# A change to a kernel

A Trainium2 kernel in raw Bass. Each change is traced through the code before it is run; then its result is given, and at the end why.

## The inputs

From the reference program:

~~~python
kernel_name = 'mk_seq_postln_d2_jaxref_r8_9afc93'
~~~

The reference program's inputs, by name, type and shape:

~~~text
L0_attn_hidden_states: float32 [4, 512, 256]
L0_attn_w_qkv: float32 [256, 768]
L0_attn_b_qkv: float32 [768]
L0_attn_w_out: float32 [256, 256]
L0_attn_b_out: float32 [256]
L0_ffn_amp_w: float32 [256, 256]
L0_ffn_amp_b: float32 [256]
L0_ffn_ph_w: float32 [256, 256]
L0_ffn_ph_b: float32 [256]
L0_ffn_ent_w: float32 [2, 256, 1024]
L0_ffn_ent_b: float32 [2, 1024]
L0_ffn_ent_pw: float32 [2, 1024, 256]
L0_ffn_ent_pb: float32 [2, 256]
L0_ffn_path_w: float32 [2, 2, 256, 256]
L0_ffn_path_b: float32 [2, 2, 256]
L0_ffn_phase: float32 [2, 2, 256]
L0_ffn_ln3_g: float32 [2, 256]
L0_ffn_ln3_b: float32 [2, 256]
L0_ffn_ln4_g: float32 [2, 256]
L0_ffn_ln4_b: float32 [2, 256]
L1_attn_cos: float32 [512, 16]
L1_attn_sin: float32 [512, 16]
L1_attn_Wq: float32 [256, 256]
L1_attn_Wk: float32 [256, 256]
L1_attn_Wv: float32 [256, 256]
L1_attn_Wo: float32 [256, 256]
L1_ffn_W1: float32 [6, 1024, 256]
L1_ffn_B1: float32 [6, 1024]
L1_ffn_W2: float32 [6, 256, 1024]
L1_ffn_B2: float32 [6, 256]
L1_ffn_LN_G: float32 [5, 256]
L1_ffn_LN_B: float32 [5, 256]
~~~

## The kernel

This version passes the check below. Parts that the changes do not touch are left out, as marked.

~~~python
from contextlib import ExitStack
import math
import numpy as np
import concourse.bass as bass
from concourse import mybir
ALU = mybir.AluOpType
ACT = mybir.ActivationFunctionType
F32 = mybir.dt.float32
F32R = mybir.dt.float32r
I32 = mybir.dt.int32
P = 128
B, S, D = 4, 512, 256
RT = S // P
KC = D // P
NT = B * RT
H, DH = 16, 16
PAIRS = H // 2
SLOT = 64
# ... lines 19 to 23 left out
FC = HID // P
# ... lines 25 to 31 left out
B_COL = G_COL + (BLOCKS - 1) * KC
# ... lines 33 to 130 left out
def put(nc, name, offset, column, shape, dt=F32, partitions=P):
    return nc.alloc_sbuf_tensor_at(name, [partitions, *shape], dt, offset=offset + 4 * column).ap()
def sems(stack, nc, names, of=""):
    return {n: stack.enter_context(nc.semaphore(of + n)) for n in names.split()}
def build(nc, A, out):
    g = Shared()
    top = ExitStack()
    with top:
        g.ps = top.enter_context(nc.psum_tensor("ps", [P, 8, 512], F32))
# ... lines 140 to 160 left out
        g.half = g.x_b.rearrange("p (b n) d -> p b (n d)", b=B).rearrange("p b (c s) -> p b c s", c=KC)
# ... lines 162 to 175 left out
        g.wave = sems(top, nc, "v_warm a_trig v_turns v_h a_hh v_gated g_zero v_c p_lin v_mv g_scale g_chain a_norm p_T a_th v_tl a_l1 v_l1 v_chain "
                      "v_scale v_mean a_root v_center g_eps", "wave_")
        g.second = sems(top, nc, "blocks_in b2_in g_ones p_unit a_exp a_v v_unit p_kv v_bd p_num v_att v_z p_attT a_atth v_attl "
                        "p_proj v_sum g_whole g_xa x3_out0 x3_out1 p_T a_xh v_xl a_w1 v_w1", "second_")
        g.feed = sems(top, nc, "p_T a_T v_T a_w v_w p_hid a_g v_gl p_out v_sum v_norm g_mul g_res g_bb "
# ... lines 181 to 194 left out
        g.small = place(top, nc, "small", 20 * D - 80)
# ... lines 196 to 231 left out
    for p, r, kind, arg in WORK_AT:
        if kind in PREVIOUS:
# ... lines 234 to 238 left out
    for p, r, kind, arg in {"first": FIRST_AT, "loop": (), "last": LAST_AT}[when]:
# ... lines 240 to 255 left out
class Uses:
    def __init__(self, before, per_entry, after):
        self.before, self.after = before, after
        self.lists = {when: per_entry(when) for when in ("first", "loop", "last")}
    def number(self, i, when, key):
        if when == "before":
            return self.before.index(key) + 1
        if when == "first":
            return len(self.before) + self.lists["first"].index(key) + 1
        start = len(self.before) + len(self.lists["first"])
        if when == "after":
            return start + (B - 2) * len(self.lists["loop"]) + len(self.lists["last"]) + self.after.index(key) + 1
        return (i - 1) * len(self.lists["loop"]) + start + self.lists[when].index(key) + 1
WORK = Uses([], lambda when: list(work_table(when).values()), [])
EXCHANGE = Uses([("neg", 0)], exchange_list, [("group", -1)])
def attention0(nc, A, g, top):
    ps, ident, ident_r, xn = g.ps, g.ident, g.ident_r, g.xn
    x_in, x_res = g.hs[:, 0, :, :], g.hs[:, 1, :, :]
    GROUPS = H // 4
    UH = H // 2
    UC = 3 * D // 2
    UP = UH // 2
    COLS = [S - P * i for i in range(RT)]
# ... lines 279 to 285 stand in the diff
    wqkv_l = put(nc, "wqkv_l", g.early, 6 * D, [KC, 3 * D], F32R)
    x_h = put(nc, "x_h", g.early, 12 * D, [KC, S], F32R)
    x_l = put(nc, "x_l", g.early, 16 * D, [KC, S], F32R)
    raw_path = put(nc, "raw_path", g.early, 0, [4, KC, D])
    raw_gate = put(nc, "raw_gate", g.early, 8 * D, [KC, 2 * D])
# ... lines 291 to 295 left out
    qkv = put(nc, "qkv", g.heads, 0, [RT, UC])
    q_stack = put(nc, "q_stack", g.heads, 6 * D, [UH, SLOT], F32R)
    k_stack = put(nc, "k_stack", g.keys, 0, [UH, SLOT], F32R)
    heads_T = g.heads_T
    wout_h = put(nc, "wout_h", g.small, HALF, [KC, D], F32R)
    wout_l = put(nc, "wout_l", g.small, HALF + 512, [KC, D], F32R)
    q_mask = put(nc, "q_mask", g.small, 1040, [S])
# ... lines 303 to 308 stand in the diff
    mod, ent_pb = g.x_a[:, 12:16, :], g.x_a[:, 8:10, :]
    ent_t = ([g.w2_raw[:, m, :] for m in range(MC0)],
             [(g.xn[:, 1, :, :], g.hs[:, 0, :, :])[m // 4][:, m % 4, :] for m in range(MC0)])
    raw_pw = (g.w1_raw[:, :, :].rearrange("p c (m d) -> p (c m) d", d=D), raw_pw1)
    raw_l1 = g.w2_raw[:, :, :].rearrange("p (n c) d -> p n c d", c=KC)
    mod_dram = nc.dram_tensor("wave_mod", (4 * D,), F32, kind="Internal").ap()
    out_T = put(nc, "out_T", g.small, 2864, [S])
    neg_max = put(nc, "neg_max", g.small, 3376, [P], F32R)
    top_score = g.top_score
    neg_rows = put(nc, "neg_rows", g.small, 3504, [2, P], F32R, 2 * RT)
    inv = put(nc, "inv", g.small, 0, [RT, 4])
    att = put(nc, "att", g.small, 3760, [RT, D])
    spare = att_h[:, :, :].rearrange("p a d -> p (a d)")
    stacks = ((q_stack, k_stack),
              (spare[:, 0:UH * SLOT].rearrange("p (h n) -> p h n", n=SLOT),
               spare[:, UH * SLOT:2 * UH * SLOT].rearrange("p (h n) -> p h n", n=SLOT)))
# ... lines 325 to 329 left out
    work, outputs, exchange = ps[:, 5, :], ps[:, 6, :], ps[:, 7, :]
    block = g.block = top.enter_context(nc.Block())
    def tile_number(i, half, t):
        return RT * (2 * i + half) + t
    def entries(eng, entry):
        entry(0, "first")
# ... lines 336 to 341 left out
        at = SG_COL + (st - 1) * KC + c
        return g.bias_col[:, at:at + 1]
    HEADS_DONE = WORK.number(B - 2, "loop", ("project", (3, RT - 1))) if B > 2 else 0
    def wait(eng, sem, count):
        if not isinstance(count, int) or count > 0:
            eng.wait_ge(sem, count)
    @block.sync
    def _(sp):
# ... lines 350 to 365 left out
        for name, at, n in (("L0_ffn_amp_b", 0, 2), ("L0_ffn_ph_b", 2, 2)):
            sp.dma_start(bias_rows[at:at + n, :],
                         A[name].rearrange("(c p) -> c p", p=P)).then_inc(s["small_in"], 16)
        for name, at, n in (("L0_ffn_ent_b", 4, 2 * MC0), ("L1_ffn_B1", 20, BLOCKS * FC),
                            ("L1_ffn_LN_G", G_COL, (BLOCKS - 1) * KC), ("L1_ffn_LN_B", B_COL, (BLOCKS - 1) * KC)):
# ... lines 371 to 386 left out
        def max_row(i, when, pair):
            sp.wait_ge(s["ex_read"], EXCHANGE.number(i, when, ("neg", pair)) + 1)
            p = pair % PAIRS
            for o in range(2):
                row = o * SLOT + 3 * DH
                sp.dma_start(heads_T[row:row + 1, p // UP, 0, p % UP, :].bitcast(F32).rearrange("o (t c) -> o t c", t=RT),
                             neg_rows[o * RT:(o + 1) * RT, p % 2, :].bitcast(F32)
                             ).then_inc(s[f"m_row{p % 2}"], 16)
        def entry(i, when):
# ... lines 396 to 398 left out
            for p in range(PAIRS):
                if p < PAIRS - 1 or when != "last":
                    max_row(i, when, p + 1)
                if p == 4 and when != "first":
                    sp.wait_ge(s["work_read"], WORK.number(i, when, ("out", 1)) + 1)
                    sp.dma_start(x_res, x_dram[:, i, :, :]).then_inc(s["xres_in"], 16)
                if p == 5 and when == "last":
                    sp.wait_ge(s["p_work"], WORK.number(i, when, ("entangle", (0, 1))))
                    for n, name in enumerate(("L1_attn_Wq", "L1_attn_Wk", "L1_attn_Wv", "L1_attn_Wo")):
                        sp.dma_start(raw_l1[:, n, :, :], A[name + "_T"].rearrange("(c p) n -> p c n", p=P)
                                     ).then_inc(s["l1_in"], 16)
        max_row(-1, "before", 0)
# ... lines 411 to 416 stand in the diff
        def heads_of(t):
            return qkv[:, t, :].rearrange("p (h c d) -> p h c d", h=UH, c=3)
        def rotate(i, when, half, t):
            n = tile_number(i, half, t)
            if when == "before":
                pool.wait_ge(s["first_v"], n + 1)
            else:
                pool.wait_ge(s["work_read"], WORK.number(i, when, ("project", (half, t))) + 1)
            wait(pool, s["g_rope"], n)
# ... lines 426 to 434 left out
            pool.tensor_tensor(r, by_cos, by_sin, ALU.add).then_inc(s["g_rope"], 1)
        def values(half, t):
            u = half % 2
            pool.tensor_copy(val[:, t, u * UH:(u + 1) * UH, 0:DH], heads_of(t)[:, :, 2, :]
                             ).then_inc(s["g_val"], 1)
        def select(i, p, r):
            pool.wait_ge(s["a_exp"], 2 * ((i * PAIRS + p) * RT + r + 1))
            diagonal = probs[:, p % 2, :, OFF[J_ORDER[r]]:OFF[J_ORDER[r]] + P]
            pool.affine_select(diagonal, diagonal, [[0, 2], [1, P]], ALU.is_ge, 0.0, base=0,
                               channel_multiplier=-1).then_inc(s["g_sel"], 1)
        def stack_low(i, half, t):
            pool.wait_ge(s["a_stack"], tile_number(i, half, t) + 1)
# ... lines 447 to 449 left out
            pool.tensor_tensor(k_stack[:, :, 2 * DH:3 * DH], heads[:, :, 1, :],
                            k_stack[:, :, 0:DH].bitcast(F32), ALU.subtract).then_inc(s["stack_low"], 1)
        def keep(b, t, last=False):
            if t == 0:
                if last:
                    pool.wait_ge(s["work_read"], WORK.number(B - 1, "last", ("offset", 2)) + 1)
                pool.wait_ge(s["v_norm"], b + 2)
# ... lines 457 to 459 left out
            if t == RT - 1:
                ins.then_inc(s["g_x1"], 1)
# ... lines 462 to 467 left out
        def entry(i, when):
            table = work_table(when)
            for p in range(PAIRS):
                for r in range(RT):
# ... lines 472 to 477 left out
                    for half, t in VALUES_AT.get((p, r), ()):
                        if of_entry(when, half):
                            if t == 0:
                                wait(pool, s["p_out"], i * GROUPS + (half - 1) * GROUPS // 2)
# ... lines 482 to 489 left out
        for t in range(RT):
            if t == 2:
                pool.wait_ge(s["wsplit_h"], 3)
                pool.tensor_tensor(wout_l[:, :, :], raw_out, wout_h[:, :, :].bitcast(F32),
                                   ALU.subtract).then_inc(s["g_wout"], 1)
# ... lines 495 to 503 left out
    def _(act):
# ... lines 505 to 508 left out
        def weights_high(u):
            cols = slice(u * UC, (u + 1) * UC)
            act.wait_ge(s[f"qkv_in{u}"], 16)
            act.activation(wqkv_h[:, :, cols], raw_qkv[:, :, cols], ACT.Copy).then_inc(s["wsplit_h"], 1)
        def high(i, when, kind, arg):
            act.wait_ge(s["p_work"], WORK.number(i, when, (kind, arg)))
            if kind == "x_T":
                act.activation(x_h[:, arg, :], work, ACT.Copy).then_inc(s["a_xT"], 1)
            elif kind == "att_T":
                act.activation(att_h[:, arg, :], work, ACT.Copy).then_inc(s["a_attT"], 1)
            else:
                act.activation(g.xT_h[:, i - 1, arg, :], work, ACT.Copy).then_inc(s["a_nT"], 1)
        def stack_high(i, half, t, pair=stacks[0]):
            q_s, k_s = pair
            act.wait_ge(s["g_rope"], tile_number(i, half, t) + 1)
            heads = qkv[:, t, :].rearrange("p (h c d) -> p h c d", h=UH, c=3)
            act.activation(q_s.rearrange("p h (n d) -> p h n d", d=DH)[:, :, 0:3:2, :],
                           bcast(heads[:, :, 0, :], 2, [P, UH, 2, DH]), ACT.Copy)
            act.activation(k_s.rearrange("p h (n d) -> p h n d", d=DH)[:, :, 0:2, :],
                           bcast(heads[:, :, 1, :], 2, [P, UH, 2, DH]), ACT.Copy).then_inc(s["a_stack"], 1)
        def copy_k(i, when, half, t):
            u = half % 2
            act.wait_ge(s["p_work"], WORK.number(i, when, ("stack", (half, t))))
            act.activation(heads_T[:, u, 1, :, t * P:(t + 1) * P],
                           work.rearrange("p (b c) -> p b c", c=P), ACT.Copy).then_inc(s["work_read"], 1)
        def copy_q(i, when, half, t):
            u = half % 2
# ... lines 536 to 541 stand in the diff
                act.wait_ge(s["p_score"], ((i * PAIRS + p) * RT + r) * 2 + o + 1)
                act.activation(probs[:, p % 2, o, OFF[j]:OFF[j] + COLS[j]],
                               ps[:, score_bank(r, o), 0:COLS[j]], ACT.Exp).then_inc(s["a_exp"], 1)
        def matrix_high(st):
            src = raw_path[:, MATRIX_AT[st], :, :]
            act.wait_ge(s["v_matrix"], MATRIX_NUMBER[st])
            if st == 0:
                ins = act.activation(g.stage_w_h[:, st, :, :], src, ACT.Copy)
            else:
                for c in range(KC):
                    ins = act.activation(g.stage_w_h[:, st, c, :], src[:, c, :], ACT.Copy, scale=row_gain(st, c))
            ins.then_inc(s["a_split"], 1)
        def gate_weights_high():
            act.wait_ge(s["gate_in"], 32)
            act.wait_ge(s["stack_low"], tile_number(B - 1, 1, RT - 1) + 1)
            act.wait_ge(s["g_val"], 2 * RT * B)
            act.activation(g.gate_h, raw_gate, ACT.Copy).then_inc(s["a_gate_h"], 1)
# ... lines 559 to 566 left out
        def copy_outputs(i, when, q, use):
            act.wait_ge(s["p_out"], i * GROUPS + q + 1)
            act.wait_ge(s["p_ex"], EXCHANGE.number(i, when, use))
            act.activation(out_T[:, :], outputs, ACT.Copy).then_inc(s["a_out"], 1)
        def entry(i, when):
            table = work_table(when)
            for p in range(PAIRS):
                for r in range(RT):
                    exponentials(i, p, r)
                    if when == "last" and p * RT + r < len(raw_loads):
                        act.wait_ge(s["p_work"], HEADS_DONE)
                        dst, src, name = raw_loads[p * RT + r]
                        act.dma_start(dst, src).then_inc(s[name], 16)
                    if r == 2 and p % 2 == 0 and (p or when != "first"):
                        copy_outputs(i, when, p // 2 - 1, ("neg", p + 1))
                    kind, arg = table.get((p, r), (None, None))
                    if kind == "stack":
                        copy_k(i, when, *arg)
# ... lines 585 to 590 stand in the diff
                        gate_weights_high()
                    if when == "last" and (p, r) in MATRIX_HIGH_AT:
                        matrix_high(MATRIX_HIGH_AT[p, r])
        def first_copies(t):
            act.wait_ge(s["first_s"], t + 1)
            for n, bank in zip((1, 0), first_banks[t]):
                act.activation(heads_T[:, 0, n, :, t * P:(t + 1) * P], ps[:, bank, :].rearrange("p (b c) -> p b c", c=P),
                               ACT.Copy).then_inc(s["first_copied"], 1)
        weights_high(0)
        for c in range(KC):
            act.wait_ge(s["first_T"], c + 1)
            act.activation(x_h[:, c, :], ps[:, c, :], ACT.Copy).then_inc(s["a_xT"], 1)
# ... lines 603 to 605 left out
        act.activation(wave_phase[:, 3, :], wave_phase[:, 1, :], ACT.Sin).then_inc(s["a_sin"], 1)
        act.wait_ge(s["mask_v"], 1)
        for t in range(RT):
            if t >= 2:
                act.wait_ge(s["first_s"], t - 1)
# ... lines 611 to 616 stand in the diff
        stack_high(-1, 3, 0)
        act.activation(wave_phase[:, 2, 0:1], wave_phase[:, 3, 0:1], ACT.Exp)
        act.wait_ge(s["g_wout"], 1)
        entries(act, entry)
        copy_outputs(B - 1, "last", GROUPS - 1, ("group", GROUPS - 2))
        for n in range(4):
            gate_function(act, g, n)
        for c in range(KC):
            act.wait_ge(s["p_tail"], c + 1)
            act.activation(att_h[:, c, :], ps[:, c, :], ACT.Copy).then_inc(s["a_attT"], 1)
# ... lines 627 to 631 left out
        for n in range(2):
            ins = act.activation(g.stage_c_hl[:, n:STAGES:2, :], g.stage_c[:, 1 - n:STAGES:2, :], ACT.Copy)
        ins.then_inc(s["a_c"], 1)
        for c in range(KC):
            act.wait_ge(s["p_tail"], 5 + c)
            act.activation(g.xT_h[:, B - 1, c, :], ps[:, 2 + c, :], ACT.Copy).then_inc(s["a_nT"], 1)
# ... lines 638 to 640 left out
    def _(pe):
        def max_pass(i, p, t, unit_at):
            if p % UP == 0:
                if unit_at[1] == "before":
                    pe.wait_ge(s["first_copied"], 2 * (t + 1))
                else:
                    key = ("stack", (1 if p else 2, t))
                    pe.wait_ge(s["work_read"], WORK.number(*unit_at, key) + 1)
                    pe.wait_ge(s["ex_read"], EXCHANGE.number(*unit_at, key) + 1)
            for o in range(2):
                n = (i * PAIRS + p) * 2 * RT + 2 * t + o
                rows = slice(o * SLOT, (o + 1) * SLOT)
                pe.wait_ge(s["v_max"], n + 1)
                pe.matmul(ps[:, o, 0:(t + 1) * P], heads_T[rows, p // UP, 0, p % UP, t * P:(t + 1) * P],
                          heads_T[rows, p // UP, 1, p % UP, 0:(t + 1) * P], start=True, stop=True).then_inc(s["p_max"], 1)
        def score_pass(i, p, r):
# ... lines 657 to 659 left out
            wait(pe, s["a_exp"], ((i * PAIRS + p) * RT + r) * 2 - (0 if r == 0 else 1))
            for o in range(2):
                rows = slice(o * SLOT, (o + 1) * SLOT)
                pe.matmul(ps[:, score_bank(r, o), 0:COLS[j]], heads_T[rows, p // UP, 1, p % UP, j * P:(j + 1) * P],
                          heads_T[rows, p // UP, 0, p % UP, j * P:S], start=True, stop=True).then_inc(s["p_score"], 1)
        def value_pass(i, q, r):
            j = J_ORDER[r]
            if r == 0:
                pe.wait_ge(s["a_out"], i * GROUPS + q + 1)
                if q % 2 == 0:
                    pe.wait_ge(s["g_val"], 2 * RT * i + (q // 2 + 1) * RT)
            pe.wait_ge(s["g_sel"], (i * PAIRS + 2 * q + 1) * RT + r + 1)
# ... lines 672 to 676 left out
            if r == RT - 1:
                mm.then_inc(s["p_out"], 1)
        def max_rows(i, when, p, pair):
            pe.wait_ge(s["v_neg"], pair + 3)
            pe.wait_ge(s["ex_read"], EXCHANGE.number(i, when, ("neg", p)))
            pe.transpose(exchange[:, 0:P].bitcast(F32R), neg_max[:, :], ident_r[:, :]).then_inc(s["p_ex"], 1)
        def transpose_outputs(i, when, q):
            pe.wait_ge(s["a_out"], i * GROUPS + q + 2)
            pe.wait_ge(s["ex_read"], EXCHANGE.number(i, when, ("group", q if when != "after" else -1)))
# ... lines 686 to 697 stand in the diff
            for p in range(UP):
                mm = pe.transpose(bank[:, p * P:(p + 1) * P].bitcast(F32R),
                                  heads[:, 2 * p:2 * p + 2, :].rearrange("p a b -> p (a b)"), ident_r[:, :])
            return mm
        def project_out(bank, half):
            for t in (2 * half, 2 * half + 1):
                n = 0
                for c in range(KC):
                    for x, w in ((att_h, wout_h), (att_h, wout_l), (att_l, wout_h)):
                        mm = pe.matmul(bank[:, (t % 2) * D:(t % 2 + 1) * D],
                                       x[:, c, t * P:(t + 1) * P], w[:, c, :], start=(n == 0), stop=(n == 5))
                        n += 1
            return mm
        def use_work(i, when, kind, arg):
            if (kind, arg) == ("stack", (1, 1)) and when != "last":
                pe.wait_ge(s["ex_read"], EXCHANGE.number(i, when, (kind, arg)))
# ... lines 714 to 720 stand in the diff
            elif kind == "out":
                mm = project_out(work, arg)
            elif kind == "bias":
                pe.wait_ge(s["small_in"], 96 + 16 * 2 * (STAGES - 1))
                mm = pe.transpose(work[:, 0:BIAS_COLS], bias_rows[:, :], ident[0:BIAS_COLS, 0:BIAS_COLS])
            elif kind in ("entangle", "constant"):
                l = arg[0] if kind == "entangle" else arg
# ... lines 728 to 733 left out
                for m in range(MC0):
                    col = 4 + l * MC0 + m
                    if kind == "entangle":
# ... lines 737 to 739 left out
                    mm = pe.matmul(work[:, 0:D], lhsT, raw_pw[l][:, m, :], start=(m == 0), stop=(m == MC0 - 1))
            elif kind == "offset":
                pe.wait_ge(s["v_matrix"], MATRIX_NUMBER[arg])
                for c in range(KC):
                    col = SB_COL + (arg - 1) * KC + c
                    mm = pe.matmul(work[:, 0:D], g.bias_col[:, col:col + 1].broadcast_to([P, P]),
                                   raw_path[:, MATRIX_AT[arg], c, :], start=(c == 0), stop=(c == KC - 1))
            else:
# ... lines 748 to 750 left out
                elif kind == "att_T":
                    pe.wait_ge(s["ex_read"], EXCHANGE.number(i, when, ("group", -1)) + 1)
                    src = att
                else:
                    pe.wait_ge(s["v_norm"], i + 1)
# ... lines 756 to 758 left out
            mm.then_inc(s["p_work"], 1)
            if kind == "stack":
                pe.wait_ge(s["ex_read"], EXCHANGE.number(i, when, (kind, arg)))
# ... lines 762 to 766 left out
        def entry(i, when):
            table = work_table(when)
            for p in range(PAIRS):
                for r in range(RT):
# ... lines 771 to 791 left out
                    if (p, r) in KEEP_AT[when]:
                        count, use = KEEP_AT[when][p, r]
                        wait(pe, s["work_read"], WORK.number(i, when, use))
                        keep_busy(work, count)
        def first_project(half, t, bank):
            project(ps[:, bank, :], half, t).then_inc(s["first_p"], 1)
        def first_stack(t):
            pe.wait_ge(s["stack_low"], t + 1)
# ... lines 800 to 832 left out
        pe.wait_ge(s["first_v"], 2)
        first_stack(1)
        first_project(3, 1, 7)
        pe.wait_ge(s["first_v"], 4)
# ... lines 837 to 847 left out
        for t in range(RT):
            keep_busy(outputs, (4, 3, 2, 2)[t])
            max_pass(0, 1, t, (-1, "before"))
            if t == 0:
                pe.wait_ge(s["first_v"], 8)
# ... lines 853 to 865 left out
        pe.wait_ge(s["work_read"], WORK.number(B - 1, "last", ("next_T", KC - 1)) + 1)
        pe.wait_ge(s["a_exp"], 2 * B * PAIRS * RT)
# ... lines 868 to 873 left out
        pe.wait_ge(s["ex_read"], EXCHANGE.number(B, "after", ("group", -1)) + 1)
# ... lines 875 to 879 left out
        for half in range(2):
# ... lines 881 to 883 left out
        pe.wait_ge(s["v_norm"], B + 1)
# ... lines 885 to 888 left out
    def _(v):
# ... lines 890 to 892 left out
        v.sem_inc(s["v_max"], 2)
        v.sem_inc(s["v_neg"], 2)
# ... lines 895 to 907 left out
        def maximum(i, p, t):
            if t == 0:
                v.wait_ge(s["v_neg"], i * PAIRS + p + 1)
            for o in range(2):
                v.wait_ge(s["p_max"], (i * PAIRS + p) * 2 * RT + 2 * t + o + 1)
                v.tensor_tensor_reduce(
                    ps[:, o, 0:(t + 1) * P], ps[:, o, 0:(t + 1) * P], q_mask[:, S - (t + 1) * P:S],
                    1.0, MASKED, ALU.add, ALU.max,
                    top_score[:, p % 2, o * RT + t:o * RT + t + 1]).then_inc(s["v_max"], 1)
        def negate(i, p):
            v.wait_ge(s["v_max"], (i * PAIRS + p + 1) * 2 * RT + 2)
            v.tensor_scalar(neg_max[:, 0:2 * RT], top_score[:, p % 2, :], -1.0, None,
                            ALU.mult).then_inc(s["v_neg"], 1)
        def take_rows(i, when, key, pair, half):
            v.wait_ge(s["p_ex"], EXCHANGE.number(i, when, ("neg", key)))
            wait(v, s[f"m_row{pair}"], 32 * half)
            v.tensor_copy(neg_rows[:, pair, :], ps[0:2 * RT, 7, 0:P]).then_inc(s["ex_read"], 1)
        def take_outputs(i, when, q):
            v.wait_ge(s["p_ex"], EXCHANGE.number(i, when, ("group", q if when != "after" else -1)))
# ... lines 927 to 933 left out
        def low(i, when, kind, c):
# ... lines 935 to 938 left out
            elif kind == "att_T":
                high, dst = att_h[:, c, :], att_l[:, c, :]
            else:
                high, dst = g.xT_h[:, b, c, :], g.xT_l[:, b, c, :]
            v.tensor_tensor(dst, work, high.bitcast(F32), ALU.subtract).then_inc(s["work_read"], 1)
            if kind == "x_T" and c == KC - 1:
# ... lines 945 to 958 stand in the diff
                l, c = arg
                chain.settle()
                v.tensor_copy(raw_path[:, 2 * l + 1, c, :], work[:, 0:D]).then_inc(s["work_read"], 1)
                if c:
                    v.wait_ge(s["work_read"], WORK.number(i, when, (kind, arg)) + 1)
                    add_identity(2 * l + 1)
            elif kind == "constant":
                chain.settle()
                v.wait_ge(s["wave_rows_in"], 32)
                v.tensor_tensor(g.stage_c[:, 2 * arg + 1, :], work[:, 0:D], ent_pb[:, arg, :], ALU.add
                                ).then_inc(s["work_read"], 1)
            elif kind == "offset":
                chain.settle()
                at = MATRIX_AT[arg]
                if arg == 2:
                    v.wait_ge(s["work_read"], WORK.number(i, when, ("constant", 1)) + 1)
                v.tensor_tensor(g.stage_c[:, at, :], g.stage_c[:, at, :], work[:, 0:D], ALU.add
                                ).then_inc(s["work_read"], 1)
            else:
                v.wait_ge(s["g_res"], i)
                v.wait_ge(s["v_norm"], i)
                v.tensor_tensor(g.rsum[:, 2 * arg:2 * arg + 2, :], work.rearrange("p (b c) -> p b c", c=D),
                                x_res[:, 2 * arg:2 * arg + 2, :], ALU.add).then_inc(s["work_read"], 1)
        def add_identity(n):
            for c in range(KC):
                ins = v.tensor_tensor(raw_path[:, n, c, c * P:(c + 1) * P], raw_path[:, n, c, c * P:(c + 1) * P],
                                      ident[:, :], ALU.add)
# ... lines 986 to 997 left out
        def prepare():
# ... lines 999 to 1017 left out
            v.wait_ge(s["work_read"], WORK.number(B - 1, "last", ("stack", (1, RT - 1))) + 1)
            v.wait_ge(s["ex_read"], EXCHANGE.number(B - 1, "last", ("stack", (1, RT - 1))) + 1)
            v.tensor_tensor(g.gate_l, raw_gate, g.gate_h.bitcast(F32), ALU.subtract).then_inc(s["v_gate_l"], 1)
# ... lines 1021 to 1032 left out
        def normalise(i, when):
            if when == "after":
                v.wait_ge(s["v_tail"], 2 * KC)
            else:
                v.wait_ge(s["work_read"], WORK.number(i, when, ("out", 1)) + 1)
            yield from layernorm_steps(v, chain, g.lnw, g.rsum, xn[:, 0, :, :], s["v_norm"],
                                       (s["g_x1"], i))
        PREPARE_AT = ((1, 2), (1, 3), (2, 0), (2, 1), (2, 2), (2, 3), (3, 2), (3, 3), (4, 0), (5, 1), (5, 3), (6, 1),
                      (6, 3))
        def entry(i, when):
# ... lines 1043 to 1046 left out
            for n, (p, r) in enumerate(slots):
# ... lines 1048 to 1056 left out
                elif when != "last":
                    maximum(i + 1, p + 2 - PAIRS, r)
                if row_next and p != 5:
                    take_rows(i, when, p + 1, (p + 1) % 2, i * (PAIRS // 2) + (p + 1) // 2)
                if turned and (p, r) not in LOW_FIRST:
                    low(i, when, kind, arg)
# ... lines 1063 to 1069 stand in the diff
                if r == RT - 1:
                    if p + 2 < PAIRS:
                        negate(i, p + 2)
                    elif when != "last":
                        negate(i + 1, p + 2 - PAIRS)
                if (p, r) == (4, 0) and when != "first":
# ... lines 1076 to 1079 left out
        def weights_low(u):
            cols = slice(u * UC, (u + 1) * UC)
            v.wait_ge(s["wsplit_h"], u + 1)
            v.tensor_tensor(wqkv_l[:, :, cols], raw_qkv[:, :, cols], wqkv_h[:, :, cols].bitcast(F32),
                            ALU.subtract).then_inc(s["wsplit_l"], 1)
        def first_add(half, t, bank):
            n = tile_number(-1, half, t)
            u = half % 2
            v.wait_ge(s["first_p"], n + 1)
            if half == 3:
                v.wait_ge(s["stack_low"], t + 1)
                v.wait_ge(s["g_val"], t + 1)
            v.tensor_tensor(qkv[:, t, :], ps[:, bank, 0:UC], b_qkv[:, u * UC:(u + 1) * UC], ALU.add
                            ).then_inc(s["first_v"], 1)
        def first_low(t):
            v.wait_ge(s["a_stack"], t + 1)
            heads = qkv[:, t, :].rearrange("p (h c d) -> p h c d", h=UH, c=3)
            q_s, k_s = stacks[t % 2]
            v.tensor_tensor(q_s[:, :, DH:2 * DH], heads[:, :, 0, :], q_s[:, :, 0:DH].bitcast(F32), ALU.subtract)
            v.tensor_tensor(k_s[:, :, 2 * DH:3 * DH], heads[:, :, 1, :], k_s[:, :, 0:DH].bitcast(F32),
                            ALU.subtract).then_inc(s["stack_low"], 1)
# ... lines 1101 to 1111 left out
        before = phase
# ... lines 1113 to 1124 left out
        chain.step(v.scalar_tensor_tensor(turn, turn, -2.0, sin_full, ALU.mult, ALU.add))
        chain.settle()
        v.tensor_scalar(turn, turn, 1.0, None, ALU.add).then_inc(s["v_mod"], 1)
# ... lines 1128 to 1141 left out
        maximum(0, 0, 3)
        negate(0, 0)
        for t in range(RT):
            maximum(0, 1, t)
# ... lines 1146 to 1151 stand in the diff
            v.wait_ge(s["a_attT"], KC * (B - 1) + c + 1)
            v.tensor_tensor(att_l[:, c, :], ps[:, c, :], att_h[:, c, :].bitcast(F32), ALU.subtract
                            ).then_inc(s["v_tail"], 1)
        v.wait_ge(s["g_res"], B)
        v.wait_ge(s["v_norm"], B)
        for half in range(2):
            v.wait_ge(s["p_tail"], KC + half + 1)
            v.tensor_tensor(g.rsum[:, 2 * half:2 * half + 2, :], ps[:, 2 + half, :].rearrange("p (b c) -> p b c", c=D),
                            x_res[:, 2 * half:2 * half + 2, :], ALU.add).then_inc(s["v_tail"], 1)
# ... lines 1161 to 1163 left out
        for c in range(KC):
            v.wait_ge(s["a_nT"], KC * (B - 1) + c + 1)
            v.tensor_tensor(g.xT_l[:, B - 1, c, :], ps[:, 2 + c, :], g.xT_h[:, B - 1, c, :].bitcast(F32), ALU.subtract
# ... lines 1167 to 1169 left out
        for n in range(2):
            rows = g.stage_c_hl[32:64, n:STAGES:2, :]
            ins = v.tensor_tensor(rows, g.stage_c[32:64, 1 - n:STAGES:2, :], rows.bitcast(F32), ALU.subtract)
# ... lines 1173 to 1175 left out
def gate_product(pe, g, n):
    b, w, m = n // 4, n // 2 % 2, n % 2
    if n >= 4:
        pe.wait_ge(g.first["a_gate"], n - 3)
# ... lines 1180 to 1185 left out
    mm.then_inc(g.first["p_gate"], 1)
def gate_function(act, g, n):
    b, w, m = n // 4, n // 2 % 2, n % 2
    act.wait_ge(g.first["p_gate"], n + 1)
    act.activation((g.amp, g.tanh)[w][:, b, m, :], gate_bank(g, n), (ACT.Sigmoid, ACT.Tanh)[w],
                   bias=g.bias_col[:, 2 * w + m:2 * w + m + 1]).then_inc(g.first["a_gate"], 1)
def first_sine(act, g, b):
    act.wait_ge(g.first["a_gate"], 4 * (b + 1))
# ... lines 1194 to 1209 left out
def gated_high(act, g, b):
    act.wait_ge(g.wave["v_h"], b + 1)
    act.activation(g.xT_h[:, b, :, :], g.amp[:, b, :, :], ACT.Copy).then_inc(g.wave["a_hh"], 1)
# ... lines 1213 to 1216 left out
def rest(nc, A, g, out):
    ps, ident, xn, hs, block = g.ps, g.ident, g.xn, g.hs, g.block
    first, wave, second, feed = g.first, g.wave, g.second, g.feed
    amp, tanh, half = g.amp, g.tanh, g.half
# ... lines 1221 to 1287 left out
    def number(*key):
        return NORMS.index(key) + 1
    def normalised(eng, *key):
        if key in WHOLE:
            eng.wait_ge(second["g_whole"], WHOLE.index(key) + 1)
        else:
            eng.wait_ge(wave["a_norm"], number(*key))
# ... lines 1295 to 1332 left out
    def _(sp):
        sp.wait_ge(first["p_work"], WORK.number(B - 1, "last", ("constant", 1)))
# ... lines 1335 to 1370 left out
        for b in range(B - 1):
            if b < B - 2:
                sp.wait_ge(feed["v_norm"], turn_of(LAST, b))
# ... lines 1374 to 1382 left out
    def _(pool):
        pool.wait_ge(first["p_work"], WORK.number(B - 1, "last", ("constant", 1)))
        pool.memset(sel.bitcast(F32), 0.0).then_inc(wave["g_zero"], 1)
        pool.wait_ge(wave["g_zero"], 1)
        for row in (0, 32):
            pool.memset(sel[row:row + 1, :].bitcast(F32), 1.0).then_inc(wave["g_zero"], 1)
# ... lines 1389 to 1391 left out
        pool.wait_ge(first["p_gate"], 4 * B)
# ... lines 1393 to 1439 left out
        for i in range(0, LAST):
            for b in range(B):
                rows = slice(b * RT, (b + 1) * RT)
                pool.wait_ge(feed["v_norm"], turn_of(i, b))
# ... lines 1444 to 1446 left out
                pool.tensor_tensor(g.x_a[:, rows, :], g.x_a[:, rows, :],
                                   bcast(g.mlp_b[:, i, :], 1, [P, RT, D]), ALU.add).then_inc(feed["g_res"], 1)
        for b in range(B):
# ... lines 1450 to 1452 left out
            pool.tensor_tensor(g.x_a[:, rows, :], g.x_a[:, rows, :], kept(b), ALU.add).then_inc(feed["g_x3"], 1)
    @block.tensor
    def _(pe):
# ... lines 1456 to 1468 left out
        def turn(st, b):
            pe.wait_ge(wave["a_norm"], number("stage", st, b))
# ... lines 1471 to 1486 left out
        def unit(b, at):
# ... lines 1488 to 1493 left out
            if n >= 3:
                pe.wait_ge(second["a_exp"], n - 2)
# ... lines 1496 to 1547 left out
        def project(b):
            pe.wait_ge(second["v_attl"], KC * (b + 1))
            for t in range(RT):
                n = 0
                for c in range(KC):
                    for x, w in ((att_h, g.wo_h), (att_h, g.wo_l), (att_l, g.wo_h)):
                        mm = pe.matmul(ps[:, 5 + t // 2, (t % 2) * D:(t % 2 + 1) * D],
                                       x[:, c, t * P:(t + 1) * P], w[:, c, :], start=(n == 0), stop=(n == 5))
                        n += 1
            mm.then_inc(second["p_proj"], 1)
# ... lines 1558 to 1566 left out
        def transposes(i, b):
# ... lines 1568 to 1572 left out
            else:
                src, at = xn[:, b % 2, :, :], KC * turn_of(i, b)
                pe.wait_ge(feed["v_norm"], turn_of(i, b))
# ... lines 1576 to 1582 left out
        def hidden(i, b, tiles=range(FC)):
            early = i == 0
            for f in tiles:
# ... lines 1586 to 1594 left out
                if early and n < 3:
                    pe.wait_ge(second["a_exp"], B * UNITS - 2 + n)
# ... lines 1597 to 1610 left out
        def output(i, b):
# ... lines 1612 to 1626 left out
            mm.then_inc(feed["p_out"], 1)
# ... lines 1628 to 1653 left out
        pe.wait_ge(first["v_tail"], 3 * KC)
# ... lines 1655 to 1658 left out
        pe.wait_ge(first["v_split"], STAGES)
# ... lines 1660 to 1665 left out
        pe.wait_ge(first["a_gate"], 4 * B)
# ... lines 1667 to 1681 left out
        for at in range(UNITS):
# ... lines 1683 to 1719 left out
        for at in range(2, UNITS):
# ... lines 1721 to 1743 left out
    def _(act):
        def normalise(st, b):
            scale, shift = factors(act, "stage", st, b)
            for k in range(RT):
                ins = act.activation(normed(b)[:, k, :], banks(b)[k], ACT.Identity,
                                     bias=shift[:, k:k + 1], scale=scale[:, k:k + 1])
            ins.then_inc(wave["a_norm"], 1)
        def high(st, b):
            for c in range(KC):
                act.wait_ge(wave["p_T"], st * 2 * B + 2 * b + c + 1)
                act.activation(g.xT_h[:, b, c, :], ps[:, 2 * b + c, :], ACT.Copy).then_inc(wave["a_th"], 1)
        def attention_weight_high(n):
            if n == 0:
                act.wait_ge(first["l1_in"], 64)
            act.activation(attention_weights()[0][n], raw_l1[:, n, :, :], ACT.Copy).then_inc(wave["a_l1"], 1)
        def output_high(b, c):
            act.wait_ge(wave["p_T"], wave_done(b, c))
            act.activation(g.xT_h[:, b, c, :], ps[:, turn_bank(b, c), :], ACT.Copy).then_inc(wave["a_th"], 1)
        def root(*key):
# ... lines 1763 to 1768 left out
            act.activation(logs, means[:, n % 4, :, 1], ACT.Ln, bias=eps).then_inc(wave["a_root"], 1)
            act.wait_ge(wave["a_root"], 2 * n + 1)
            act.activation(roots[:, n % 4, :], logs, ACT.Exp, scale=-0.5).then_inc(wave["a_root"], 1)
        def unit(b, at):
# ... lines 1773 to 1779 left out
            act.activation(pos[:, n % 2, 0:width], ps[:, n % 3, 0:width], ACT.Relu).then_inc(second["a_exp"], 1)
            if j >= KC:
# ... lines 1782 to 1785 left out
                act.activation(v1[:, b % 2, j - KC, :, 0:P],
                               ps[:, n % 3, D:2 * D].rearrange("p (m n) -> p m n", m=KC),
                               ACT.Copy).then_inc(second["a_v"], 1)
        def attention_high(b):
            for c in range(KC):
# ... lines 1791 to 1793 left out
                act.activation(att_h[:, c, :], ps[:, 5 + c, :], ACT.Copy).then_inc(second["a_atth"], 1)
        def next_high(b, c):
            act.wait_ge(second["p_T"], KC * b + c + 1)
            act.activation(g.xT_h[:, b, c, :], ps[:, 7, :], ACT.Copy).then_inc(second["a_xh"], 1)
        def weight_high(i, w):
            if w == 0:
                act.wait_ge(w2_in, (i + 2) * 16)
                if i:
                    act.wait_ge(feed["p_out"], i * B)
# ... lines 1803 to 1806 left out
            act.activation(piece(w, w1_h, w2_h), raw_piece(w), ACT.Copy).then_inc(feed["a_w"], 1)
        def high_next(i, b):
            for c in range(KC):
                if i is None:
                    act.wait_ge(feed["p_T"], c + 1)
                    act.activation(g.xT_h[:, b, c, :], ps[:, 6 + c, :], ACT.Copy).then_inc(feed["a_T"], 1)
# ... lines 1813 to 1815 left out
                offset = g.bias_col[:, B_COL + i * KC + c:B_COL + i * KC + c + 1]
# ... lines 1817 to 1824 left out
        def gelu(i, b, f):
            n = b * FC + f
            bias = g.bias_col[:, 4 + 2 * MC0 + i * FC + f:4 + 2 * MC0 + i * FC + f + 1]
# ... lines 1828 to 1832 left out
            if f == 0 and (turn_of(i, b) > 2):
                act.wait_ge(feed["p_out"], turn_of(i, b) - 2)
            bank = ps[:, hidden_bank(i, n), :]
            act.activation(G32[n % 4], bank, ACT.Gelu, bias=bias)
            act.activation(G_h[b % 2][f], bank, ACT.Gelu, bias=bias).then_inc(feed["a_g"], 1)
# ... lines 1838 to 1916 left out
        for c in range(KC):
            act.activation(w1_h[:, c, :], g.w1_raw[:, c, :], ACT.Copy).then_inc(second["a_w1"], 1)
# ... lines 1919 to 1925 left out
        for at in range(3, UNITS):
# ... lines 1927 to 1958 left out
        chain, tiles = Chain(v, wave["v_chain"]), Chain(v, feed["v_tile"])
# ... lines 1960 to 2294 left out
        for at in range(2, UNITS):
# ... lines 2296 to 2339 left out
        elif name not in UNUSED:
# ... lines 2341 to 2368 left out
~~~

## The check

Each version is built for the chip and then run in the instruction-level simulator with its race detector on. The run must end, and the outputs must be finite and agree with the reference within bounds. A version can fail by a data race, a semaphore race, a deadlock, NaN or inf, wrong values, a read of memory that it has not written, or a refusal by the build. The simulator fills memory that was never written with NaN and refuses most reads of bytes that still belong to an earlier tile.

## Change 1, to the kernel above

~~~diff
--- before.py
+++ after.py
@@ -279,7 +279,7 @@
     OFF = [sum(COLS[:i]) for i in range(RT)]
     s = g.first = sems(top, nc, "ident_in rope_in const_in first_T first_p first_v first_s first_copied qkv_in0 qkv_in1 out_in wsplit_h wsplit_l g_wout const_v mask_v x_in xres_in g_res g_ones "
              "p_work work_read p_ex ex_read a_xT a_attT a_nT v_xT g_rope g_chain g_val a_stack stack_low "
-             "p_max v_max v_neg m_row0 m_row1 p_score a_exp g_sel p_out a_out v_chain v_norm g_x1 "
+             "g_one a_bias v_bias_low p_max v_max v_neg m_row0 m_row1 p_score a_exp g_sel p_out a_out v_chain v_norm g_x1 "
              "phase_in v_turn a_sin v_mod mod_out mod_in small_in wave_rows_in path_in gate_in ent_in l1_in last_in "
              "v_bias v_matrix a_split v_split a_gate_h v_gate_l p_gate a_gate p_tail v_tail a_c")
     wqkv_h = put(nc, "wqkv_h", g.early, 0, [KC, 3 * D], F32R)
@@ -303,6 +303,9 @@
     rope = put(nc, "rope", g.rope_place, 0, [2, RT, 4])
     b_qkv = put(nc, "b_qkv", g.small, 1552, [3 * D])
     b_out = put(nc, "b_out", g.small, 2320, [D])
+    b_rows = put(nc, "b_rows", g.small, 1552, [3 * D], F32R)
+    b_spare = put(nc, "b_spare", g.small, 3760, [3 * D], F32R)
+    one_rows = put(nc, "one_rows", g.small, 3504, [P], F32R)
     turned = put(nc, "turned", g.small, 2576, [2, 2 * UH * 4])
     wave_phase = put(nc, "wave_phase", g.small, 2704, [4, 4 * D // P])
     bias_rows = put(nc, "bias_rows", g.small, 2736, [P], F32, BIAS_COLS)
@@ -411,6 +414,11 @@
         entries(sp, entry)
     @block.gpsimd
     def _(pool):
+        pool.memset(one_rows[SLOT:P, :].bitcast(F32), 0.0).then_inc(s["g_one"], 1)
+        pool.wait_ge(s["g_one"], 1)
+        for row in (SLOT, SLOT + 32):
+            pool.memset(one_rows[row:row + 1, :].bitcast(F32), 1.0).then_inc(s["g_one"], 1)
+            pool.wait_ge(s["g_one"], 2 + (row > SLOT))
         pool.memset(val[:, :, :, DH:2 * DH], 1.0).then_inc(s["g_ones"], 1)
         pool.wait_ge(s["rope_in"], 32)
         chain = Chain(pool, s["g_chain"])
@@ -536,6 +544,12 @@
             act.wait_ge(s["p_ex"], EXCHANGE.number(i, when, ("stack", (half, t))))
             act.activation(heads_T[:, u, 0, :, t * P:(t + 1) * P],
                            exchange.rearrange("p (b c) -> p b c", c=P), ACT.Copy).then_inc(s["ex_read"], 1)
+        def copy_heads(i, when, half, t):
+            n = tile_number(i, half, t)
+            act.wait_ge(s["p_work"], WORK.number(i, when, ("project", (half, t))))
+            wait(act, s["stack_low"], n - RT + 1)
+            wait(act, s["g_val"], n - RT + 1)
+            act.activation(qkv[:, t, :], work[:, 0:UC], ACT.Copy).then_inc(s["work_read"], 1)
         def exponentials(i, p, r):
             j = J_ORDER[r]
             for o in range(2):
@@ -585,6 +599,8 @@
                         copy_q(i, when, *arg)
                     elif kind in ("x_T", "att_T", "next_T"):
                         high(i, when, kind, arg)
+                    elif kind == "project":
+                        copy_heads(i, when, *arg)
                     if (p, r) in HIGH_AT and of_entry(when, HIGH_AT[p, r][0]):
                         stack_high(i, *HIGH_AT[p, r])
                     if when == "last" and (p, r) == (2, 3):
@@ -611,6 +627,8 @@
             stack_high(-1, 2, t, stacks[t % 2])
             if t:
                 first_copies(t - 1)
+        act.wait_ge(s["first_v"], 2 * RT)
+        act.activation(b_spare[SLOT:P, :], b_qkv[SLOT:P, :], ACT.Copy).then_inc(s["a_bias"], 1)
         act.wait_ge(s["out_in"], 16)
         act.activation(wout_h[:, :, :], raw_out, ACT.Copy).then_inc(s["wsplit_h"], 1)
         first_copies(RT - 1)
@@ -686,12 +704,12 @@
             for t in range(RT):
                 mm = pe.transpose(exchange[:, t * P:(t + 1) * P], out_T[:, t * P:(t + 1) * P], ident[:, :])
             mm.then_inc(s["p_ex"], 1)
-        def project(bank, half, t):
+        def project(bank, half, t, stop=True):
             u, n = half % 2, 0
             for c in range(KC):
                 for x, w in ((x_h, wqkv_h), (x_h, wqkv_l), (x_l, wqkv_h)):
                     mm = pe.matmul(bank[:, 0:UC], x[:, c, t * P:(t + 1) * P],
-                                   w[:, c, u * UC:(u + 1) * UC], start=(n == 0), stop=(n == 5))
+                                   w[:, c, u * UC:(u + 1) * UC], start=(n == 0), stop=(stop and n == 5))
                     n += 1
             return mm
         def turn_stack(bank, heads):
@@ -714,7 +732,13 @@
                 keep_busy(exchange, 3)
             wait(pe, s["work_read"], WORK.number(i, when, (kind, arg)))
             if kind == "project":
-                mm = project(work, *arg)
+                if (i, when) == (0, "first") and arg == (2, 0):
+                    pe.wait_ge(s["g_one"], 3)
+                    pe.wait_ge(s["v_bias_low"], 1)
+                project(work, *arg, stop=False)
+                u = arg[0] % 2
+                mm = pe.matmul(work[:, 0:UC], one_rows[SLOT:P, :], b_rows[SLOT:P, u * UC:(u + 1) * UC],
+                               start=False, stop=True)
             elif kind == "stack":
                 pe.wait_ge(s["stack_low"], tile_number(i, *arg) + 1)
                 mm = turn_stack(work, k_stack)
@@ -945,14 +969,7 @@
                 v.sem_inc(s["v_xT"], 1)
         def take_work(i, when, kind, arg):
             v.wait_ge(s["p_work"], WORK.number(i, when, (kind, arg)))
-            if kind == "project":
-                half, t = arg
-                u, n = half % 2, tile_number(i, half, t)
-                wait(v, s["stack_low"], n - RT + 1)
-                wait(v, s["g_val"], n - RT + 1)
-                v.tensor_tensor(qkv[:, t, :], work[:, 0:UC], b_qkv[:, u * UC:(u + 1) * UC], ALU.add
-                                ).then_inc(s["work_read"], 1)
-            elif kind == "bias":
+            if kind == "bias":
                 v.tensor_copy(g.bias_col[:, :], work[:, 0:BIAS_COLS]).then_inc(s["work_read"], 1)
                 v.sem_inc(s["v_bias"], 1)
             elif kind == "entangle":
@@ -1063,7 +1080,7 @@
                 kind, arg = table.get((p, r), (None, None))
                 if when == "last" and (p, r) in PREPARE_AT:
                     next(work_ahead)
-                if kind in ("project", "out", "bias", "entangle", "constant", "offset"):
+                if kind in ("out", "bias", "entangle", "constant", "offset"):
                     take_work(i, when, kind, arg)
                 if group_at(p, r, when):
                     take_outputs(i, when, p // 2 - 1)
@@ -1146,6 +1163,9 @@
             if t == 0:
                 take_rows(-1, "before", 0, 0, 0)
         negate(0, 1)
+        v.wait_ge(s["a_bias"], 1)
+        v.tensor_tensor(b_rows[SLOT + 32:P, :], b_qkv[SLOT + 32:P, :], b_spare[SLOT + 32:P, :].bitcast(F32), ALU.subtract)
+        v.tensor_copy(b_rows[SLOT:SLOT + 32, :], b_spare[SLOT:SLOT + 32, :].bitcast(F32)).then_inc(s["v_bias_low"], 1)
         entries(v, entry)
         take_outputs(B - 1, "after", GROUPS - 1)
         for c in range(KC):
~~~

### Trace

1. Hunks in order.
- H1 adds semaphores `g_one`, `a_bias`, `v_bias_low`.
- H2 adds `b_rows` (column 1552, 768 wide, F32R, the bytes of `b_qkv`), `b_spare` (3760, 768 wide, starting on `att`) and `one_rows` (3504, 128 wide, on `neg_rows`).
- H3: Pool memsets `one_rows[64:128]` to 0, then rows 64 and 96 to 1.
- H4, H5: ACT `copy_heads` copies `work[:, 0:UC]` (bank 5) to `qkv[:, t, :]` for kind "project".
- H6: ACT copies `b_qkv[64:128]` to `b_spare[64:128]`.
- H7, H8: `project` gains `stop`; a seventh matmul adds `one_rows` × `b_rows` into bank 5.
- H9, H10: the DVE "project" branch is removed.
- H11: DVE writes `b_rows[96:128]` and `b_rows[64:96]`.

2. `one_rows` against `neg_rows`. Both start at column 3504. `neg_rows` has `2 * RT` = 8 partitions (0 to 7). `one_rows` is written and read only on 64 to 127, columns 3504 to 3631. `neg_max` ends at 3376 + 128 = 3504. The accesses are disjoint. `g_one` counts 1, 2, 3, with waits 1, 2 + (64 > 64) = 2, 2 + (96 > 64) = 3, each after its own increment. PE waits for 3. Start partitions 64 and 96 are quadrant starts, and the memsets go through `.bitcast(F32)` to SBUF, which Pool may write.

3. Extent of `b_spare`. It covers 3760 to 4527. `att` is [4, 256] and covers 3760 to 4783, and `small` holds 20·256 − 80 = 5040 columns. `b_spare` lies wholly inside `att`, so no space is added. Is `att` in use at that time? Its writer is in `take_outputs` (body left out), behind `p_ex` for a "group" use. On DVE those calls come inside or after `entries(v, entry)`, after H11 and after `v.wait_ge(s["a_bias"], 1)`. So the ACT write of `b_spare` precedes the writes of `att`. The two DVE reads of `b_spare` precede them on the same queue, with many waits between.

4. ACT bias copy (H6). `act.wait_ge(s["first_v"], 2 * RT)` needs 8 calls of `first_add`: half 2 gives n = 4·(−2+2)+t = 0 to 3, half 3 gives 4 to 7. Can it deadlock? For half 3, `first_add` needs `first_p`, `stack_low` ≥ t+1 and `g_val` ≥ t+1. `first_low(t)` needs `a_stack` ≥ t+1, and `stack_high(-1, 2, t)` for t = 0 to 3 is issued before the new wait. `first_copies(3)` now comes after it. In the printed PE lines `pe.wait_ge(s["first_v"], 8)` follows `max_pass(0, 1, 0, ...)`. On DVE, `maximum(0, 0, 3)` needs `first_copied` ≥ 8, hence `first_copies(3)`. A cycle exists if the eighth `first_add` comes after `maximum(0, 0, 3)` or needs `first_copies(3)`. The prologue order (lines 800 to 847, 1128 to 1141) is left out, so no cycle is shown. The same wait orders the load of `b_qkv` before the ACT read, since `first_add` has already read it.

5. In-place rewrite of `b_qkv` (H11). Earlier readers are the eight `first_add` calls and the ACT copy. The chain `first_v` ≥ 8 → ACT copy → `a_bias` → DVE wait covers both. The `tensor_tensor` reads `b_qkv[96:128]` and writes the same bytes as `b_rows[96:128]`, element for element in one instruction. Both SBUF inputs start at partition 96, one quadrant, so the rule on differing start quadrants is met. The `tensor_copy` touches partitions 64 to 95 of `b_rows` and `b_spare`, disjoint from its neighbour's write. After the change no printed line reads `b_qkv` again.

6. Is the first DVE write covered? Only the `tensor_copy` increments `v_bias_low`. The Trainium skill, "PSUM — Partial Sum Buffer", states that the VectorE queue is strict FIFO and that an engine-attached update fires on completion. The subtract stands directly before the copy on that queue, so PE's wait for `v_bias_low` ≥ 1 follows both. All 64 rows × 768 columns are written under the name `b_rows` before PE reads them.

7. Is the PE wait on the first "project"? The guard is `(i, when) == (0, "first") and arg == (2, 0)`. The prologue projects tiles 0 to 7, which are i = −1 with halves 2 and 3. Entry 0 continues at tile_number(0, 2, 0) = 8, then 9 to 11, then half 3 as 12 to 15. So (2, 0) is first by numbering; `WORK_AT` is left out. DVE reaches H11 after `take_rows(-1, "before", 0, 0, 0)` and `negate(0, 1)`, and its waits up to there, like the one on `a_bias`, are for prologue work, so the PE wait closes no cycle.

8. The extra matmul. `lhsT` is [64, 128], `rhs` is [64, 384], both from partition 64, both F32R, output 384 ≤ 512 columns. Flags: n = 0 has start, five accumulate, the seventh has `start=False, stop=True`. The sum is row 64 (high part) plus row 96 (b − high), with zeros on the other 62 rows, whose `b_rows` values are finite copies. This equals the bias, given that `b_qkv` is the same on all partitions, as its use in `first_add` implies.

9. Row tiles in bank 5. The six K = 128 matmuls and the K = 64 matmul write one bank with no semaphore between them. The same PSUM page reports a collision for writes from different row tiles of one tiling mode. Here the first six span rows 0 to 127 and the seventh uses 64 to 127, which overlap, so they are not two disjoint tiles of one mode. The Trainium skill, "TensorE: Matmul & The Clock Gate", states that matmuls start and end in program order. The next bank-5 use waits on `work_read`. Whether the detector treats a mixed-size pair as a conflict, the Trainium skill does not say; the risk stays open.

10. Removed DVE block. Its waits on `p_work`, `stack_low` and `g_val` move unchanged to `copy_heads`: tile 8 waits for 8 − 4 + 1 = 5, tile 15 for 12, tile 31 for 28. ACT's own earlier read of `qkv[:, t]` in `stack_high` is covered, because `stack_low` n+1 waits on `a_stack` n+1. DVE loses a wait on `p_work`, but `take_work` repeats one for each remaining kind.

11. `work_read` counting. Each use of bank 5 waits for number(use) on PE, and each reader waits for `p_work`, directly or through ACT's `high`, so increments from ACT and DVE stay in one chain. `rotate` waits for number + 1, which only `copy_heads` of that tile can now supply. No wait can be met by a different increment.

12. ACT ordering. `copy_heads` blocks ACT until `stack_low` and `g_val` reach n − 3. `stack_low` of tile n − 4 needs a `stack_high` issued earlier on ACT, and `values` at t = 0 waits on `p_out`, which needs `g_sel` and `a_exp`. If `HIGH_AT` or `VALUES_AT` placed these at or after the project's slot, ACT would stall; within a slot `stack_high` follows `copy_heads`. The tables are left out. The old DVE wait also gated `maximum` and `take_rows`, so a late placement would already have held the pipeline, though not on an identical path. Inside `entries(act, entry)`, ACT reads bank 5 only between `p_work` and `work_read`.

13. Weighing. No printed line shows a certain fault. The possible ones, in order met: a prologue cycle at the `first_v` wait (step 4), a bank conflict for the half-height matmul (step 9), an ACT stall (step 12). The riskiest new access is PE's read of `b_rows`, closed by `pe.wait_ge(s["v_bias_low"], 1)`. The forecast is that the version passes.

Verdict before the run: it passes the check (chance of passing: 62 in 100).

### Result

The version passed the check. It also gave the right result on a Trainium2 chip.

## Why change 1 passed

A near version failed with a data race:

~~~text
RaceCondition: Serialization hazard (Pool instruction with Q7 core 0 writing SBUF partitions 64-79 then Pool instruction with Q7 core 4 writing SBUF partitions 64-79): the earlier instruction is Pool instruction #6 and engine Pool is only synchronized with Pool instructions through #5 when the current instruction issues; two Q7 cores both reading, or both writing, the same 16 SBUF partitions at the same time can corrupt data and hang the Pool engine (seen on trn2 hardware). Make the Pool engine wait for the earlier instruction's completion before it issues the current one.
Earlier instruction:
[cut]
~~~

From that version to this one:

~~~diff
--- before.py
+++ after.py
@@ -419,4 +419,5 @@
         for row in (SLOT, SLOT + 32):
             pool.memset(one_rows[row:row + 1, :].bitcast(F32), 1.0).then_inc(s["g_one"], 1)
+            pool.wait_ge(s["g_one"], 2 + (row > SLOT))
         pool.memset(val[:, :, :, DH:2 * DH], 1.0).then_inc(s["g_ones"], 1)
         pool.wait_ge(s["rope_in"], 32)
~~~

The weak place was the Pool setup of `one_rows`. In the near version the loop's `pool.memset(one_rows[row:row + 1, :].bitcast(F32), 1.0)` had no wait behind it, so `pool.memset(val[:, :, :, DH:2 * DH], 1.0)` followed unsynchronized.

The message names Q7 core 0, then core 4, both writing partitions 64-79, with Pool synchronized through #5 and #6 the earlier one. The instructions are cut. The pair is likely the one-row memset at partition 64 and the full-height `val` memset. `pool.wait_ge(s["g_one"], 1)` had covered only the zeroing.

The deciding rule comes from the message: two cores may not write the same 16 partitions at once, whatever the columns. The Trainium skill, "GPSIMD Engine Reference", states that consecutive Pool instructions are no barrier between cores. On trn2 this has been seen to corrupt data and hang the engine, as the message says; the near version was not run on a chip.

`pool.wait_ge(s["g_one"], 2 + (row > SLOT))` waits for 2 after row 64 and for 3 after row 96, so both memsets complete before `val` is touched. In the earlier kernel the `val` memset was the first instruction of this Pool block, with no one-row memset before it in the block. The bias path is held by `v.wait_ge(s["a_bias"], 1)` and `pe.wait_ge(s["v_bias_low"], 1)`.

The trace in hindsight. Step 2 came closest: it counted the `g_one` waits 1, 2, 3 correctly, but never asked what they guard and skipped the neighbouring `val` memset. Step 13 therefore ranked the read of `b_rows` riskiest, while the near version broke on Pool.

The run settles the prologue cycle of step 4, the stall of step 12 and, for the detector, the bank-5 doubt of step 9; the chip run was also right. Steps 3, 4, 7 and 12 rested on left-out lines. Step 8 inferred that `b_qkv` is equal on all partitions. Step 6 took completion of the subtract from FIFO queue order; the detector accepted it.

To carry over. When a change adds one-row Pool memsets ahead of another Pool write in which a different Q7 core writes the same 16 partitions, check that a wait between them covers the memsets' completion, or an explicit drain. The simulator's message counts the partitions, so different columns do not clear the pair.
